# A change to a kernel

A Trainium2 kernel in raw Bass. Each change is traced through the code before it is run; then its result is given, and at the end why.

## The inputs

From the reference program:

~~~python
kernel_name = 'mk_vit_tower_cls_d1_tok_img4096_r4_869221'
~~~

The reference program's inputs, by name, type and shape:

~~~text
x: float32 [32, 128, 64, 2]
cls_tok: float32 [1, 1, 1024]
L0_tok_log_dt: float32 [128]
L0_tok_B: float32 [128, 64, 2]
L0_tok_inv_A_real: float32 [128, 64]
L0_tok_A_imag: float32 [128, 64]
L0_attn_Wq: float32 [1024, 1024]
L0_attn_Wk: float32 [256, 1024]
L0_attn_Wv: float32 [256, 1024]
L0_attn_Wo: float32 [1024, 1024]
L0_ffn_w: float32 [1024, 1024]
L0_ffn_b: float32 [1024]
~~~

## The kernel

This version passes the check below. Parts that the changes do not touch are left out, as marked.

~~~python
from contextlib import ExitStack
from dataclasses import dataclass
import math
from typing import Any
import numpy as np
import concourse.bass as bass
from concourse import mybir
F32 = mybir.dt.float32
F32R = mybir.dt.float32r
BF16 = mybir.dt.bfloat16
I32 = mybir.dt.int32
ALU = mybir.AluOpType
ACT = mybir.ActivationFunctionType
AX = mybir.AxisListType
P = 128
NB = 32
NH = 128
NS = 64
L = 1024
JB = 8
PB = L // JB
HEADS, HKV, DH = 32, 8, 32
GQ = HEADS // HKV
HALVES = HEADS // 16
EC = L // P
KV = HKV * DH
QKV = L + 2 * KV
NBLK = QKV // 512
BK = 512
# ... lines 30 to 73 left out
def number(tile):
    return 2 * tile[0] + tile[1]
def nth(tile):
    return number(tile) + 1
def fixed(tile):
    return isinstance(tile[0], int)
def at(tile, n):
    return fixed(tile) and number(tile) == n
def exists(tile, count):
    return not fixed(tile) or 0 <= number(tile) < count
def has_rows(tile):
    return not fixed(tile) or -1 <= number(tile) < NB
def last_rows(tile):
    return at(tile, -1)
def at_least(eng, sem, value):
    if isinstance(value, int) and value <= 0:
        return
    eng.wait_ge(sem, value)
# ... lines 92 to 177 left out
def mix_stage(nc, ctx, x, log_dt, B, inv_A, A_im, consts, h_dram, sbuf, psum, cst, ident_b, half_c, less_magic, magic,
# ... lines 179 to 181 left out
    def sem(name):
        return ctx.enter_context(nc.semaphore("mix_" + name))
# ... lines 184 to 257 left out
    def gpsimd(pool):
# ... lines 259 to 276 left out
        nc.gpsimd.tensor_tensor(den[:], den[:], te[:], ALU.add).then_inc(den_ready, 1)
# ... lines 278 to 287 left out
    def tensor(pe, between):
# ... lines 289 to 296 left out
        for kind, i in TURNS:
            if kind == "g":
# ... lines 299 to 304 left out
                for q in range(4):
                    part, slot = divmod(4 * i + q, JB)
                    mm = nc.tensor.transpose(g_ps[:, part, slot, :],
                                             dup[:, 4 * i + q].rearrange("h n r -> h (n r)"), ident)
                mm.then_inc(turned, 1)
# ... lines 310 to 320 left out
            if kind == "swap":
                hs = NH // XR
                mm = nc.tensor.matmul(bank[:], swap, c1[:, i * hs:(i + 1) * hs, :].rearrange("p h c -> p (h c)"),
                                      start=True, stop=True)
            elif kind == "x":
                for q in range(4):
                    mm = nc.tensor.transpose(bank[:, q * P:(q + 1) * P],
                                             xin[:, 4 * i + q].rearrange("h n r -> h (n r)"), ident)
            else:
                for q, slot in enumerate((S_DECAY, S_TURN)):
                    mm = nc.tensor.transpose(bank[:, q * P:(q + 1) * P],
                                             dup[:, slot].rearrange("h n r -> h (n r)"), ident)
            mm.then_inc(turned, 1)
        for k in range(NCP):
            pe.wait_ge(powers_ready, k + 1)
            for half in range(2):
                if k > 0:
                    pe.wait_ge(products, 2 * k + half + 1)
                for i in range(PAIRS):
# ... lines 340 to 345 left out
                    for e in range(2):
                        for jj in range(2):
                            h = 2 * i + e
                            slots = slice(jj * (JB // 2), (jj + 1) * (JB // 2))
                            cols = slice((2 * e + jj) * PB, (2 * e + jj + 1) * PB)
                            for term in (m1, m2):
                                mm = nc.tensor.matmul(bank[:, cols],
# ... lines 353 to 355 left out
                    mm.then_inc(rows_ready, 1)
                    if (k, half) == (NCP - 1, 1):
                        between(i)
    def scalar(act, between, load_last_rows):
        def copy_round(r):
# ... lines 361 to 363 left out
            if kind == "x":
                nc.scalar.copy(c1[:, :, 4 * i:4 * i + 4].rearrange("p h c -> p c h"),
                               bank[:].rearrange("p (c h) -> p c h", c=4)).then_inc(turned_out, 1)
            elif kind == "swap":
                hs = NH // XR
                nc.scalar.copy(c2[:, i * hs:(i + 1) * hs, :].rearrange("p h c -> p (h c)"),
                               bank[:]).then_inc(turned_out, 1)
            else:
                nc.scalar.copy(rates[:], bank[:, 0:2 * P].rearrange("p (q h) -> p q h", q=2)).then_inc(turned_out, 1)
        def magnitudes(k, h0, n):
            if h0 == 0:
                at_least(act, rows_ready, 2 * PAIRS * (k - 2))
# ... lines 376 to 380 left out
        def sine(k):
            act.wait_ge(fracs, k + 1)
            at_least(act, powers_ready, k)
# ... lines 384 to 406 left out
        for k in range(NCP):
            for half in range(2):
                if k >= 1:
                    act.wait_ge(rows_stored[half], 16 * JB // 2 * k)
                for i in range(PAIRS):
                    act.wait_ge(rows_ready, unit(k, half, i + 1))
                    nc.scalar.copy(ho[:, half, 2 * i:2 * i + 2, :],
# ... lines 414 to 422 left out
    def vector(v):
# ... lines 424 to 428 left out
        V = nc.vector
# ... lines 430 to 433 left out
        def whole(k):
            v.wait_ge(phases, k + 1)
            at_least(v, fracs, k)
            V.tensor_scalar(kb[:], yb[:, k % 2], MAGIC, -MAGIC, ALU.add, ALU.add).then_inc(wholes, 1)
# ... lines 438 to 442 left out
        link(V.tensor_scalar(tb[:], di[:], 1.0 / (2.0 * math.pi), MAGIC, ALU.mult, ALU.add))
        link(V.tensor_scalar(tb[:], tb[:], -MAGIC, None, ALU.add))
        link(V.scalar_tensor_tensor(ta[:], tb[:], -6.28125, di[:], ALU.mult, ALU.add))
        link(V.scalar_tensor_tensor(ta[:], tb[:], -(2.0 * math.pi - 6.28125), ta[:], ALU.mult, ALU.add))
# ... lines 447 to 452 left out
        for slot in range(1, JB):
            V.tensor_scalar(wj[:, 0, slot - 1, :], turn[:], float(PB * block_of(slot)), 0.25, ALU.mult, ALU.add)
            last = V.tensor_scalar(wj[:, 1, slot - 1, :], turn[:], float(PB * block_of(slot)), None, ALU.mult)
        link(last)
        link(V.tensor_scalar(wk[:], wj[:], MAGIC, -MAGIC, ALU.add, ALU.add))
# ... lines 458 to 460 left out
        for f in (720.0, 120.0, 24.0, 6.0, 2.0, 1.0):
            link(V.scalar_tensor_tensor(em[:], em[:], 1.0 / f, tb[:], ALU.add, ALU.mult))
        for _ in range(6):
            link(V.scalar_tensor_tensor(em[:], em[:], 2.0, em[:], ALU.add, ALU.mult))
# ... lines 465 to 467 left out
        link(V.tensor_scalar(tc[:], tb[:], -1.0, 1.0, ALU.mult, ALU.add))
        link(V.tensor_tensor(tc[:], tc[:], em[:], ALU.mult))
        link(V.tensor_tensor(tc[:], tc[:], tb[:], ALU.subtract))
        link(V.scalar_tensor_tensor(tb[:], em[:], 1.0, s1[:], ALU.add, ALU.mult))
        v.wait_ge(den_ready, 1)
        link(V.reciprocal(den[:], den[:]))
# ... lines 474 to 478 left out
        link(V.tensor_tensor(s2[:], s2[:], tc[:], ALU.add))
        V.scalar_tensor_tensor(s1[:], s1[:], 2.0, den[:], ALU.mult, ALU.mult)
        link(V.scalar_tensor_tensor(s2[:], s2[:], -2.0, den[:], ALU.mult, ALU.mult))
        def times(re, im, t, ar, ai, br, bi, between=lambda: None):
# ... lines 483 to 488 left out
            link(V.tensor_tensor(im, im, t, ALU.add))
        v.wait_ge(phases, 1)
        V.tensor_scalar(kb[:], yb[:, 0], MAGIC, -MAGIC, ALU.add, ALU.add).then_inc(wholes, 1)
# ... lines 492 to 508 left out
        def coefficients(k, half):
            at_least(v, rows_ready, unit(k - 1, half, PAIRS))
# ... lines 511 to 529 left out
        for half in range(2):
# ... lines 531 to 535 left out
        V.tensor_copy(ident_b[:], ident).then_inc(products, 2)
# ... lines 537 to 544 left out
def attention_stage(nc, ctx, cls, h_dram, p_dram, ctx_dram, tail_dram, ml_dram, v0_dram, scale_dram, sbuf, psum, small_sb, cst,
                    ident_b, half_c, less_magic, magic, h_stored, products, rows_out, powers_ready, raw_in, load_w, shared):
    XROUNDS = EC * P // BK
# ... lines 548 to 550 left out
    def sem(name):
        return ctx.enter_context(nc.semaphore("att_" + name))
# ... lines 553 to 556 left out
    cls_sb, w_raw, wq, wq8 = sbuf["cls_sb"], sbuf["w_raw"], sbuf["wq"], sbuf["wq8"]
# ... lines 558 to 563 left out
    ps = [psum[f"att_ps{i}"] for i in range(8)]
    S_BANK = ps[0:4]
    C_BANK = ps[4]
    Y_BANK = ps[5]
# ... lines 568 to 613 left out
    inverse_ready = sem("inverse_ready")
# ... lines 615 to 635 left out
    def x_bank(n, r):
        return C_BANK if r == 1 else Y_BANK
# ... lines 638 to 672 left out
    def load_last_rows(eng, rows, parts):
        eng.wait_ge(rows_out, 8 * NCP)
        for j in parts:
            cols = L // GQ
            eng.dma_start(hbuf[0:NB, 1, j * cols:(j + 1) * cols], rows[NB * j:NB * j + NB]).then_inc(h_end_in, 16)
# ... lines 678 to 682 left out
    def sync(sp, load_ahead):
        def store(b, half):
            sp.wait_ge(ctx_ready, 2 * number(b) + half + 1)
            sp.dma_start(ctx_dram[bass.ds(number(b), 1), :, half * BK:(half + 1) * BK]
# ... lines 687 to 697 left out
        def turn_w(u):
            sp.wait_ge(quantised, u + 1)
            sp.dma_start(wq8[:, :, u * P:(u + 1) * P], wq[:, u % 2, :], transpose=True).then_inc(w_turned[u % 2], 16)
# ... lines 701 to 719 left out
        def body(t):
            c = shifted(t, -2)
            if exists(shifted(t, 2), NB) and fixed(t) and number(t) <= 0:
# ... lines 723 to 765 left out
        for half in range(2):
            sp.wait_ge(h_stored[half], 16 * JB // 2 * NCP)
        iterations(sp, body)
    def gpsimd(pool, lower_ahead):
# ... lines 770 to 773 left out
        def rope_sum(t, blk):
            cols = KV if blk == 0 else BK
# ... lines 776 to 779 left out
            elif blk == 0:
                at_least(pool, k_turned, number(t))
                dst = rsk[:]
            else:
                at_least(pool, q_turned, 2 * number(t) + blk - 1)
                dst = rsq[:]
            G.tensor_tensor(dst, ra[rows, 0:cols], rb[rows, 0:cols], ALU.add
                            ).then_inc(rope_ready, NBLK if last_rows(t) else 1)
        def normalise(n, r):
# ... lines 789 to 791 left out
            cols = slice(r * BK, (r + 1) * BK)
            G.tensor_scalar(xn[:, cols], hbuf[:, n[1], cols], mv[:, 0:1], rstd[:], ALU.subtract, ALU.mult
                            ).then_inc(xn_ready, 1)
        def round_w(u):
            pool.wait_ge(winv_ready, u + 1)
            G.tensor_scalar(w_raw[:, u % 4, :], w_raw[:, u % 4, :], winv[:, u:u + 1], MAGIC, ALU.mult, ALU.add
# ... lines 798 to 800 left out
        def normalise_p(b, g):
            n = STEPS * number(b) + g
            pool.wait_ge(inverse_ready, n + 1)
# ... lines 804 to 814 left out
        def body(t):
# ... lines 816 to 825 left out
            for s in range(STEPS):
                if s == 2 and exists(b, NB):
                    pool.wait_ge(v_stored, nth(b) + 1)
                    if not fixed(b) or number(b) >= 2:
# ... lines 830 to 866 left out
    def pe_round(pe, r):
# ... lines 868 to 879 left out
        bank = ps[r % 4 + (4 if r < R_MIX else 0)]
        for q in range(4):
            src = xn[:, (4 * i + q) * P:(4 * i + q + 1) * P] if kind == "x" else \
                raw[i // EC][:, q, (i % EC) * P:(i % EC + 1) * P]
            mm = nc.tensor.transpose(bank[:, q * P:(q + 1) * P], src, ident)
        mm.then_inc(turned, 1)
    def tensor(pe, turn_wo, project_ahead):
        PARTS = ((xT_hi, w_hi), (xT_hi, w_lo), (xT_lo, w_hi))
        def project(t, n0, n1):
            for n in range(n0, n1):
                blk, r = divmod(n, EC * 3)
                e, part = divmod(r, 3)
                q = NBLK * nth(t) + blk
                bank = PROJ[(t[1] + blk) % 2]
                if r == 0:
                    if not (at(t, 0) and blk == 0):
                        at_least(pe, rot_ready, q - 1)
                    if blk == 2:
                        pe.wait_ge(v_stored, nth(t) + 1)
                    if at(t, 0) and blk == 1:
                        pe.wait_ge(v_stored, 1)
                    if last_rows(t):
                        pe.wait_ge(hi_done, R_MIX + XROUNDS)
                        pe.wait_ge(lo_done, R_MIX + XROUNDS)
                    if at(t, 0) and blk > 0:
                        pe.wait_ge(hi_done, R_ALL - EC * (2 - blk))
                        pe.wait_ge(lo_done, R_ALL - EC * (2 - blk))
                if blk == 0 and r in (0, EC * 3 // 2):
                    half = r // (EC * 3 // 2)
                    pe.wait_ge(x_hi, 2 * nth(t) + half + 1)
                    pe.wait_ge(x_lo, 2 * nth(t) + half + 1)
                x_part, w_part = PARTS[part]
                tok = 0 if blk == 0 and not last_rows(t) else 1
                mm = nc.tensor.matmul(bank[:], x_part[:, t[1], e, tok:tok + P], w_part[blk][:, e, :],
                                      start=(r == 0), stop=(r == EC * 3 - 1))
                if r == EC * 3 - 1:
                    mm.then_inc(projected, NBLK if last_rows(t) else 1)
        def turn_k(t):
            u = number(t)
            pe.wait_ge(rope_ready, NBLK * nth(t) + 1)
            at_least(pe, q_stored, 2 * u)
            pe.wait_ge(x_lo, 2 * nth(t) + 2)
            for a in range(HALVES):
                mm = nc.tensor.transpose(Y_BANK[:, a * P:(a + 1) * P], rsk[:, a * P:(a + 1) * P], ident)
            mm.then_inc(k_turned, 1)
        def turn_q(b, half):
# ... lines 926 to 933 left out
            for q in range(GQ):
                mm = nc.tensor.transpose(Y_BANK[:, q * P:(q + 1) * P], rsq[:, q * P:(q + 1) * P], ident)
            mm.then_inc(q_turned, 1)
        def turn_x(n, r):
            pe.wait_ge(xn_ready, XROUNDS * nth(n) + r + 1)
            at_least(pe, x_lo, 2 * nth(n))
            at_least(pe, k_stored, number(n))
            if r == 1 and exists(shifted(n, -3), NB):
                pe.wait_ge(ctx_ready, 2 * number(shifted(n, -3)) + 1)
            for q in range(4):
                mm = nc.tensor.transpose(x_bank(n, r)[:, q * P:(q + 1) * P],
                                         xn[:, (4 * r + q) * P:(4 * r + q + 1) * P], ident)
            mm.then_inc(x_turned, 1)
        def scores(b, half):
            at_least(pe, masked, STEPS * number(b) + 4 * half)
            pe.wait_ge(q_stored, 2 * number(b) + half + 1)
            pe.wait_ge(k_stored, number(b) + 1)
            for q in range(GQ):
                for j in range(4):
                    rows = slice(DH * j, DH * (j + 1))
                    mm = nc.tensor.matmul(S_BANK[j][:, q * P:(q + 1) * P], qT[rows, half, q, :],
                                          kT[rows, b[1], half, :], start=True, stop=True)
            mm.then_inc(scored, 1)
        def weigh(b, half):
# ... lines 958 to 960 left out
            at_least(pe, ctx_ready, 2 * u + half)
            if half == 1 and exists(shifted(b, 3), NB):
                pe.wait_ge(x_lo, 2 * nth(shifted(b, 3)) + 2)
            for j in range(4):
                g = 4 * half + j
                for q in range(GQ):
                    mm = nc.tensor.matmul(C_BANK[DH * q:DH * (q + 1), j * P:(j + 1) * P],
# ... lines 968 to 970 left out
            mm.then_inc(weighed, 1)
        def body(t):
# ... lines 973 to 976 left out
            for s in range(STEPS):
# ... lines 978 to 981 left out
                if has_rows(t):
                    project(t, min(s * per_step, count), min(s * per_step + ahead, count))
# ... lines 984 to 998 left out
                if has_rows(t):
                    project(t, min(s * per_step + ahead, count), min((s + 1) * per_step, count))
# ... lines 1001 to 1005 left out
    def act_round(act, r):
# ... lines 1007 to 1010 left out
        bank = ps[r % 4 + (4 if r < R_MIX else 0)]
        if kind == "x":
            nc.scalar.copy(xT_hi[:, :, 4 * i:4 * i + 4, 0],
                           bank[:].rearrange("p (c k) -> p c k", c=4)[:, :, 0].unsqueeze(1)
                           .to_broadcast([P, 2, 4])).then_inc(hi_done, 1)
        else:
            nc.scalar.copy(w_hi[i // EC][:, i % EC, :], bank[:]).then_inc(hi_done, 1)
    def scalar(act, copy_wo, upper_ahead, load_wo, load_first):
        def store_k(t):
            act.wait_ge(k_turned, number(t) + 1)
            nc.scalar.copy(kT[:, t[1]], Y_BANK[:, 0:HALVES * P].rearrange("p (a k) -> p a k", a=HALVES)
                           ).then_inc(k_stored, 1)
        def store_q(t, half):
            act.wait_ge(q_turned, 2 * number(t) + half + 1)
            at_least(act, q_saved, 2 * number(t) + half - 1)
            nc.scalar.copy(qT[:, half], Y_BANK[:].rearrange("p (q k) -> p q k", q=GQ)).then_inc(q_stored, 1)
        def exponentials(b, g):
            n = STEPS * number(b) + g
            act.wait_ge(negmax_ready, n + 1)
            at_least(act, p_turned, n - 3)
# ... lines 1031 to 1035 left out
        def split_x(n, r):
            act.wait_ge(x_turned, 2 * nth(n) + r + 1)
            nc.scalar.copy(xT_hi[:, n[1], 4 * r:4 * r + 4, 1:WHOLE],
                           x_bank(n, r)[:].rearrange("p (c k) -> p c k", c=4)).then_inc(x_hi, 1)
        def store_v(t):
            bank = PROJ[t[1]]
            act.wait_ge(rot_ready, NBLK * nth(t) + (NBLK if last_rows(t) else 1))
            if last_rows(t):
                for half in range(2):
                    act.wait_ge(h_stored[half], 16 * JB // 2 * NCP)
                nc.scalar.copy(v_end[0:NB], bank[0:NB, KV:2 * KV]).then_inc(v_stored, 1)
                return
            at_least(act, v_moved, number(t))
            nc.scalar.copy(v_new[:], bank[:, KV:2 * KV]).then_inc(v_stored, 1)
        def context(b, half):
            u = 2 * number(b) + half
            act.wait_ge(weighed, u + 1)
            at_least(act, ctx_stored[half], 16 * number(b))
            at_least(act, ctx_saved, u - 1)
            nc.scalar.copy(ctxo[:, half, :], C_BANK[:]).then_inc(ctx_ready, 1)
        def quantise_w(u):
# ... lines 1057 to 1063 left out
            at_least(act, w_turned[u % 2], 16 * (u // 2))
            nc.scalar.activation(wq[:, u % 2, :], w_raw[:, u % 4, :], ACT.Identity, bias=less_magic[:]
                                 ).then_inc(quantised, 1)
        def body(t):
            b, c, n = shifted(t, -1), shifted(t, -2), shifted(t, 1)
            for s in range(STEPS):
                if s == 0 and exists(shifted(t, 2), NB) and not (fixed(t) and number(t) <= 0):
# ... lines 1071 to 1108 left out
    def vector(v, lower_wo, finish_ahead):
        V = nc.vector
# ... lines 1111 to 1122 left out
        def statistics(n):
# ... lines 1124 to 1129 left out
            for q in range(2):
                V.bn_stats(st[rows, q, :], hbuf[rows, n[1], q * BK:(q + 1) * BK]).then_inc(stats, 1)
# ... lines 1132 to 1135 left out
            V.tensor_scalar(ve[rows], mv[rows, 1:2], 1e-5, None, ALU.add).then_inc(var_ready, 1)
        def normalise_last_rows(n):
# ... lines 1138 to 1140 left out
            for r in range(XROUNDS):
                cols = slice(r * BK, (r + 1) * BK)
                V.tensor_scalar(xn[rows, cols], hbuf[rows, n[1], cols], mv[rows, 0:1], rstd[rows],
# ... lines 1144 to 1150 left out
        def rotate(t, blk):
            n = NBLK * nth(t) + blk
            heads = HKV if blk == 0 else BK // DH
# ... lines 1154 to 1164 left out
            at_least(v, rope_ready, n)
# ... lines 1166 to 1172 left out
        def part_turned(b, g):
            n = STEPS * number(b) + g
            v.wait_ge(p_ready, n + 1)
            at_least(v, p_parted[g % 2], 256 * number(b) + 64 * (g // 2))
# ... lines 1177 to 1181 left out
        def mask(b, g):
            n = STEPS * number(b) + g
            v.wait_ge(scored, 2 * number(b) + g // 4 + 1)
            at_least(v, exp_done, n - 1)
            V.tensor_tensor(sm[:, g % 2], S_BANK[g % 4][:].rearrange("p (q k) -> p q k", q=GQ),
                            cst[:, C_MASK:C_MASK + P].unsqueeze(1).to_broadcast([P, GQ, P]),
                            ALU.add).then_inc(masked, 1)
        def row_maximum(b, g):
            n = STEPS * number(b) + g
            if g == 0 and (not fixed(b) or number(b) >= 2):
# ... lines 1192 to 1195 left out
        def inverse(b, g):
            n = STEPS * number(b) + g
            v.wait_ge(exp_done, n + 1)
            at_least(v, p_ready, n - 1)
            V.reciprocal(ri[:, g % 2, :], ml[:, b[1], 1, heads_of(g)]).then_inc(inverse_ready, 1)
        def scale_w(u):
# ... lines 1202 to 1208 left out
            V.reciprocal(winv[:, u:u + 1], wsc[:, u:u + 1]).then_inc(winv_ready, 1)
# ... lines 1210 to 1249 left out
        def cls_statistics():
            v.wait_ge(cls_in, 16)
            for q in range(2):
                V.bn_stats(st[:, q, :], cls_sb[:, q * BK:(q + 1) * BK]).then_inc(cls_stats, 1)
# ... lines 1254 to 1256 left out
            V.tensor_scalar(ve[:], mv[:, 1:2], 1e-5, None, ALU.add).then_inc(cls_var_ready, 1)
# ... lines 1258 to 1274 left out
def ffn_stage(nc, ctx, bias, h_dram, ctx_dram, tail_dram, v0_dram, scale_dram, ml_dram, out, sbuf, psum, cst, ident_b, half_c,
              small_sb, wo_in, shared, x_turned, scored, rope_ready, xn_ready, exp_done):
    NT = NB + 1
    WO_ROUNDS = 2 * EC
    PER_HALF = 3 * EC
    TURN_COUNT = 16
    def sem(name):
        return ctx.enter_context(nc.semaphore("ffn_" + name))
    wo_raw, wo_hi, wo_lo, wq8 = sbuf["wo_raw"], sbuf["wo_hi"], sbuf["wo_lo"], sbuf["wq8"]
    w_scale, bias_sb, ctx_in = sbuf["w_scale"], sbuf["bias_sb"], sbuf["ctx_in"]
    h_in = [sbuf["h_in0"], sbuf["h_in1"]]
    cT_hi, cT_lo, h1, hb, xn, xr = sbuf["cT_hi"], sbuf["cT_lo"], sbuf["h1"], sbuf["hb"], sbuf["f_xn"], sbuf["xr"]
    ya, yo, xq, xqT, ctxo = sbuf["ya"], sbuf["yo"], sbuf["xq"], sbuf["xqT"], sbuf["ctxo"]
    prod, ctx_end, c_end = sbuf["prod"], sbuf["ctx_end"], sbuf["c_end"]
    q_end, k_end, v_end = sbuf["q_end"], sbuf["k_end"], sbuf["v_end"]
    ml_end, s_end, nm_end, e_end, w_end = sbuf["ml_end"], sbuf["s_end"], sbuf["nm_end"], sbuf["e_end"], sbuf["w_end"]
    st, mv, ve, rstd, gate, xm, xs, xi = small_sb
    ident = cst[:, C_ID:C_ID + P]
    C_BANK = [psum["ffn_c0"], psum["ffn_c1"]]
# ... lines 1294 to 1299 stand in the diff
    wo_lo_done = sem("wo_lo_done")
    scales_in = sem("scales_in")
    bias_in = sem("bias_in")
    ctx_loaded = [sem(f"ctx_loaded{i}") for i in range(2)]
# ... lines 1304 to 1314 left out
    normed = sem("normed")
    max_ready = sem("max_ready")
    scale_ready = sem("scale_ready")
    inverse_ready = sem("inverse_ready")
# ... lines 1319 to 1324 stand in the diff
    out_ready = sem("out_ready")
    last_ready = sem("last_ready")
    out_stored = [sem(f"out_stored{i}") for i in range(2)]
    c_end_turned = sem("c_end_turned")
# ... lines 1329 to 1332 left out
    end_ready = sem("end_ready")
    weighed, masked, p_parted, p_turned = shared["weighed"], shared["masked"], shared["p_parted"], shared["p_turned"]
    ctx_ready = shared["ctx_ready"]
    ctx_stored, ctx_saved, ml_stored = shared["ctx_stored"], shared["ctx_saved"], shared["ml_stored"]
    q_saved = shared["q_saved"]
    rest_out, scales_out, v_stored = shared["rest_out"], shared["scales_out"], shared["v_stored"]
# ... lines 1339 to 1344 stand in the diff
        body((0, 0))
        body((0, 1))
        body((1, 0))
# ... lines 1348 to 1355 left out
    def load_ctx(sp, n):
        if not fixed(n) or number(n) >= 2:
# ... lines 1358 to 1365 left out
    def load_h(sp, n):
        if not fixed(n) or number(n) >= 2:
# ... lines 1368 to 1376 left out
    def load_ahead(sp, i, s):
# ... lines 1378 to 1382 left out
        if (i, s) == (0, 6):
            sp.wait_ge(scored, 2 * NB)
            sp.dma_start(bias_sb[:], bias.rearrange("(a o) -> a o", a=1).to_broadcast([P, L])).then_inc(bias_in, 16)
        if (i, s) == (1, 5):
# ... lines 1387 to 1391 left out
            sp.dma_start(w_scale[:], scale_dram.to_broadcast([P, L])).then_inc(scales_in, 16)
        if (i, s) == (1, 6):
            turn_xq(sp, (0, 1))
    def turn_xq(sp, c):
        if fixed(c) and number(c) < 2:
            sp.wait_ge(xq_ready, number(c) + 1)
        sp.dma_start(xqT[:, c[1]], xq[:, c[1], :], transpose=True).then_inc(xq_turned[c[1]], 16)
    def sync(sp):
        def store(c):
            if last_rows(c):
# ... lines 1402 to 1409 stand in the diff
                             yo[:, c[1], :]).then_inc(out_stored[c[1]], 16)
        def body(t):
            if at(t, NB - 2):
                sp.wait_ge(end_ready, 1)
                sp.dma_start(tail_dram[0:NB], ctx_end[0:NB]).then_inc(rest_out, 16)
            c, n, m = shifted(t, -1), shifted(t, 1), shifted(t, 2)
# ... lines 1416 to 1427 stand in the diff
            if at(t, 2):
                sp.wait_ge(v0_out, 16)
                for q in range(GQ):
# ... lines 1431 to 1437 left out
        for p in range(2):
            sp.wait_ge(out_stored[p], 16 * ((NT + 1 - p) // 2 + (p == NB % 2)))
# ... lines 1440 to 1442 left out
    def lower_ctx(eng, vec, n, r):
        eng.wait_ge(c_hi, 2 * number(n) + r + 1)
        vec.tensor_tensor(cT_lo[:, n[1], 4 * r:4 * r + 4, :].rearrange("p c k -> p (c k)"), turned_ctx(n, r),
                          cT_hi[:, n[1], 4 * r:4 * r + 4, :].rearrange("p c k -> p (c k)").bitcast(F32),
                          ALU.subtract).then_inc(c_lo, 1)
    def lower_ahead(pool, i, s):
        n = {(0, 1): (0, 0), (0, 4): (0, 1), (1, 0): (1, 0)}.get((i, s))
        if n is not None:
            for r in range(2):
                lower_ctx(pool, nc.gpsimd, n, r)
        if (i, s) == (0, 6):
            inverse_deviation(pool, (0, 0))
    def gpsimd(pool):
        def save_last_ctx():
            pool.wait_ge(ctx_ready, 2 * NB)
# ... lines 1458 to 1463 stand in the diff
            if exists(n, NT) and not last_rows(n) and not (fixed(n) and number(n) < AHEAD + 1):
                for r in range(2):
                    lower_ctx(pool, nc.gpsimd, n, r)
# ... lines 1467 to 1474 stand in the diff
                    cols = slice(half * BK, (half + 1) * BK)
                    if half == 0:
# ... lines 1477 to 1493 stand in the diff
        u = number(t)
        for n in range(n0, n1):
            half, r = divmod(n, PER_HALF)
            e, part = divmod(r, 3)
            if n == 0:
                pe.wait_ge(c_hi, 2 * u + 2)
                pe.wait_ge(c_lo, 2 * u + 2)
            if r == 0:
                at_least(pe, resid, 2 * u + half - 1)
            c_part, w_part = PARTS[part]
            mm = nc.tensor.matmul(O_BANK[half][:], c_part[:, t[1], e, :], w_part[:, e, half * BK:(half + 1) * BK],
                                  start=(r == 0), stop=(r == PER_HALF - 1))
            if r == PER_HALF - 1:
                mm.then_inc(out_proj, 1)
    def turn_wo(pe, r, rot_ready, q_stored):
# ... lines 1509 to 1520 left out
        for q in range(4):
            mm = nc.tensor.transpose(WO_BANK[r % 4][:, q * P:(q + 1) * P],
                                     wo_raw[:, 4 * b + q, f * P:(f + 1) * P], ident)
        mm.then_inc(wo_turned, 1)
    def project_ahead(pe, i, s):
# ... lines 1526 to 1530 left out
        if n is not None:
            t, part = divmod(n, 4)
            project(pe, divmod(t, 2), part * PER_HALF // 2, (part + 1) * PER_HALF // 2)
    def copy_wo(act, r):
        b, f = divmod(r, EC)
        act.wait_ge(wo_turned, r + 1)
        nc.scalar.copy(wo_hi[:, f, b * BK:(b + 1) * BK], WO_BANK[r % 4][:]).then_inc(wo_hi_done, 1)
    def lower_wo(v, r):
        b, f = divmod(r, EC)
        v.wait_ge(wo_hi_done, r + 1)
        nc.vector.tensor_tensor(wo_lo[:, f, b * BK:(b + 1) * BK], WO_BANK[r % 4][:],
                                wo_hi[:, f, b * BK:(b + 1) * BK].bitcast(F32), ALU.subtract).then_inc(wo_lo_done, 1)
    def upper_ctx(act, n):
        if not fixed(n) or number(n) >= 2:
# ... lines 1545 to 1547 left out
        for r in range(2):
            if last_rows(n):
                act.wait_ge(c_turned, r + 1)
            nc.scalar.copy(cT_hi[:, n[1], 4 * r:4 * r + 4, :].rearrange("p c k -> p (c k)"),
# ... lines 1552 to 1556 left out
    def tensor(pe):
        def turn_last_rows(n, r):
            pe.wait_ge(ctx_loaded[n[1]], 16 * (n[0] + 1))
            for q in range(4):
                mm = nc.tensor.transpose(C_BANK[r][:, q * P:(q + 1) * P],
                                         ctx_in[:, n[1], (4 * r + q) * P:(4 * r + q + 1) * P], ident)
            mm.then_inc(c_turned, 1)
        def turn_q_end():
            pe.wait_ge(q_saved, 2 * NB)
            for c in range(EC):
                mm = nc.tensor.transpose(C_BANK[c // 4][0:NB, (c % 4) * P:(c % 4 + 1) * P], q_end[:, c, :], ident)
            mm.then_inc(q_end_turned, 1)
        def turn_c_end():
            pe.wait_ge(ctx_saved, 2 * NB)
            pe.wait_ge(end_args, 1)
# ... lines 1572 to 1594 stand in the diff
                turn_q_end()
            if at(t, 3):
                turn_c_end()
        pe.wait_ge(masked, 8 * NB)
# ... lines 1599 to 1601 left out
    def scalar(act):
        def body(t):
            c, n = shifted(t, -1), shifted(t, 1)
            if exists(n, NT) and not last_rows(n) and not (fixed(n) and number(n) < AHEAD):
                upper_ctx(act, n)
            if last_rows(n):
                upper_ctx(act, n)
# ... lines 1609 to 1614 stand in the diff
        u = number(t)
        cols = slice(half * BK, (half + 1) * BK)
        if half == 0:
            v.wait_ge(h_loaded[t[1]], 16 * (t[0] + 1))
            at_least(v, biased, u - 1)
        v.wait_ge(out_proj, 2 * u + half + 1)
        V.tensor_tensor(h1[:, t[1], cols], O_BANK[half][:], h_in[t[1]][:, cols], ALU.add).then_inc(resid, 1)
        v.wait_ge(resid, 2 * u + half + 1)
        V.bn_stats(st[:, half, :], h1[:, t[1], cols]).then_inc(stats, 1)
    def variance(v, t):
        V = nc.vector
# ... lines 1626 to 1630 left out
        V.tensor_scalar(ve[:], mv[:, 1:2], 1e-5, None, ALU.add).then_inc(var_ready, 1)
# ... lines 1632 to 1638 left out
    def vector(v):
        V = nc.vector
        def quantise(t):
            u = number(t)
            v.wait_ge(rstd_ready, u + 1)
            V.tensor_scalar(xn[:], h1[:, t[1], :], mv[:, 0:1], rstd[:], ALU.subtract, ALU.mult).then_inc(normed, 1)
# ... lines 1645 to 1653 stand in the diff
            if not fixed(t) or u >= 2:
                v.wait_ge(xq_turned[t[1]], TURN_COUNT * t[0])
            V.tensor_scalar(xq[:, t[1], :], xr[:], -MAGIC, None, ALU.add).then_inc(xq_ready, 1)
        def scale_out(c, half):
            u = number(c)
            cols = slice(half * BK, (half + 1) * BK)
            if at(c, 0) and half == 0:
                v.wait_ge(scales_in, 16)
# ... lines 1662 to 1676 stand in the diff
        linked = [0]
        def link(ins):
            linked[0] += 1
            ins.then_inc(end_link, 1)
            v.wait_ge(end_link, linked[0])
        def end_scores():
            v.wait_ge(p_turned, 8 * NB)
            v.wait_ge(q_end_turned, 1)
            for a in range(HALVES):
                t = V.tensor_tensor(prod[R, a * BK:(a + 1) * BK].rearrange("p (q r) -> p q r", q=GQ),
# ... lines 1687 to 1689 left out
            link(V.tensor_reduce(s_end[R], prod[R].rearrange("p (h d) -> p h d", d=DH), AX.X, ALU.add))
# ... lines 1691 to 1693 left out
            V.tensor_tensor(w_end[R, 1], nm_end[R], s_end[R], ALU.add).then_inc(end_args, 1)
        def end_weights():
            v.wait_ge(end_exp, 1)
            link(V.tensor_tensor(e_end[R, 0], e_end[R, 0], ml_end[R, 1], ALU.mult))
            link(V.tensor_tensor(s_end[R], e_end[R, 0], e_end[R, 1], ALU.add))
            link(V.reciprocal(s_end[R], s_end[R]))
            link(V.tensor_tensor(w_end[R], e_end[R], s_end[R].unsqueeze(1).to_broadcast([NB, 2, HEADS]), ALU.mult))
            for a in range(HALVES):
                heads = slice(16 * a, 16 * a + 16)
                t = V.tensor_tensor(
                    prod[R, a * BK:(a + 1) * BK].rearrange("p (j q d) -> p j q d", q=GQ, j=4),
# ... lines 1705 to 1709 left out
        def end_context():
            v.wait_ge(c_end_turned, 1)
            for a in range(HALVES):
                heads = slice(16 * a, 16 * a + 16)
                t = V.tensor_tensor(
                    ctx_end[R, a * BK:(a + 1) * BK].rearrange("p (j q d) -> p j q d", q=GQ, j=4),
                    C_BANK[a][R].rearrange("p (j q d) -> p j q d", q=GQ, j=4),
                    w_end[R, 0, heads].rearrange("p (q j) -> p j q", q=GQ).unsqueeze(3)
                    .to_broadcast([NB, 4, GQ, DH]), ALU.mult)
            link(t)
# ... lines 1720 to 1739 stand in the diff
            if at(t, 2):
                end_weights()
            if at(t, 3):
                end_context()
# ... lines 1744 to 1747 left out
def program(nc, x, cls_tok, log_dt, B, inv_A, A_im, Wq, Wk, Wv, Wo, w, bias, consts, out):
# ... lines 1749 to 1755 left out
    with ExitStack() as ctx:
        sbuf = overlaid(nc, ctx, MIX, MIX_LOOP, WEIGHTS, RAW, W_PREP, ATTENTION, WO_RAW, FFN)
        psum = overlaid_banks(
            nc, ctx,
# ... lines 1760 to 1766 stand in the diff
            return ctx.enter_context(nc.semaphore(name))
        cst = sb("cst", (C_KEEP,))
        ident_b = sb("ident_b", (P,), BF16)
        half_c = sb("half_c", (1,))
        less_magic = sb("less_magic", (1,))
        magic = sb("magic", (1,))
# ... lines 1773 to 1779 stand in the diff
        products = sem("mix_products")
        rows_out = sem("mix_rows_out")
        powers_ready = sem("mix_powers_ready")
        shared = {name: sem(name) for name in ("v_stored", "rope_ready", "masked", "p_turned", "weighed",
# ... lines 1784 to 1788 left out
        def load_qkv(sp):
# ... lines 1790 to 1792 left out
            for b in range(1, NBLK):
                for j in range(4):
                    sp.dma_start(sbuf[f"raw{b}"][DH * j:DH * (j + 1)],
                                 Wq[(b - 1) * BK + j * P:(b - 1) * BK + (j + 1) * P, :]
                                 .rearrange("(q d) e -> d q e", d=DH)).then_inc(raw_in[b], 16)
        def load_wo(act, i):
            b, half = divmod(i, 2)
            cols = slice(half * BK, (half + 1) * BK)
            act.dma_start(sbuf["wo_raw"][:, 4 * b:4 * b + 4, cols],
                          Wo[b * BK:(b + 1) * BK, cols].rearrange("(t p) f -> p t f", p=P)).then_inc(wo_in[i], 16)
        def load_w(sp, rows, i):
            return sp.dma_start(rows, w[2 * i * P:2 * (i + 1) * P, :].rearrange("(t p) i -> p t i", p=P))
        mix = mix_stage(nc, ctx, x, log_dt, B, inv_A, A_im, consts, h_dram, sbuf, psum, cst, ident_b, half_c, less_magic, magic,
                        h_stored, products, rows_out, powers_ready, load_qkv)
        att, turn_first, copy_first, load_cls, load_last_rows, x_turned, scored, rope_ready, xn_ready, exp_done = attention_stage(
            nc, ctx, cls_tok, h_dram, p_dram, ctx_dram, tail_dram, ml_dram, v0_dram, scale_dram, sbuf, psum, att_small, cst,
            ident_b, half_c, less_magic, magic, h_stored, products, rows_out, powers_ready, raw_in, load_w, shared)
        ffn, load_first, load_ahead, turn_wo, project_ahead, copy_wo, upper_ahead, lower_wo, finish_ahead, lower_ahead = ffn_stage(
            nc, ctx, bias, h_dram, ctx_dram, tail_dram, v0_dram, scale_dram, ml_dram, out, sbuf, psum, cst, ident_b, half_c,
# ... lines 1812 to 1854 left out
~~~

## The check

Each version is built for the chip and then run in the instruction-level simulator with its race detector on. The run must end, and the outputs must be finite and agree with the reference within bounds. A version can fail by a data race, a semaphore race, a deadlock, NaN or inf, wrong values, a read of memory that it has not written, or a refusal by the build. The simulator fills memory that was never written with NaN and refuses most reads of bytes that still belong to an earlier tile.

## Change 1, to the kernel above

~~~diff
--- before.py
+++ after.py
@@ -1294,6 +1294,8 @@
     Y_BANK = [psum["ffn_y0"], psum["ffn_y1"]]
     O_BANK = [psum["ffn_o0"], psum["ffn_o1"]]
     WO_BANK = [psum["ffn_o0"], psum["ffn_w0"], psum["ffn_w1"], psum["ffn_o1"]]
+    END_BANK = [psum["ffn_w0"], psum["ffn_w1"]]
+    XQ_BANK = psum["ffn_xq"]
     AHEAD = 3
     wo_turned = sem("wo_turned")
     wo_hi_done = sem("wo_hi_done")
@@ -1319,6 +1321,8 @@
     rounded = sem("rounded")
     xq_ready = sem("xq_ready")
     xq_turned = [sem(f"xq_turned{i}") for i in range(2)]
+    end_xq_turned = sem("end_xq_turned")
+    end_xq_stored = sem("end_xq_stored")
     dense = sem("dense")
     scaled = sem("scaled")
     biased = sem("biased")
@@ -1339,6 +1343,14 @@
     v0_out = shared["v0_out"]
     def last_rows(t):
         return at(t, NB)
+    def scale_of(t):
+        return xs[:, 2 if last_rows(t) else t[1], :]
+    def with_bias(t):
+        return prod[:] if last_rows(t) else hb[:, t[1], :]
+    def output_rows(t):
+        return xr[:] if last_rows(t) else yo[:, t[1], :]
+    def dense_bank(t):
+        return END_BANK if at(t, NB - 1) else Y_BANK
     def turned_ctx(n, r):
         return C_BANK[r][:] if last_rows(n) else ctx_in[:, n[1], r * BK:(r + 1) * BK]
     def iterations(eng, body):
@@ -1402,8 +1414,8 @@
                 sp.wait_ge(last_ready, 1)
                 for p in range(2):
                     sp.wait_ge(out_stored[p], 16 * NB // 2)
-                sp.dma_start(out[:, P, :], yo[0:NB, c[1], :]).then_inc(out_stored[c[1]], 16)
-                sp.dma_start(out[:, 0, :], yo[NB:2 * NB, c[1], :]).then_inc(out_stored[c[1]], 16)
+                sp.dma_start(out[:, P, :], output_rows(c)[0:NB]).then_inc(out_stored[c[1]], 16)
+                sp.dma_start(out[:, 0, :], output_rows(c)[NB:2 * NB]).then_inc(out_stored[c[1]], 16)
             else:
                 sp.wait_ge(out_ready, number(c) + 1)
                 sp.dma_start(out[bass.ds(number(c), 1), 1:P + 1, :].rearrange("a t e -> (a t) e"),
@@ -1416,12 +1428,12 @@
             if exists(m, NT) and not (fixed(m) and number(m) < AHEAD + 1):
                 load_ctx(sp, m)
             turned_ahead = fixed(c) and number(c) < 2
-            if exists(c, NT) and not turned_ahead:
+            if exists(c, NT) and not turned_ahead and not last_rows(c):
                 sp.wait_ge(xq_ready, number(c) + 1)
                 sp.wait_ge(dense, 2 * number(c) - 2)
             if exists(n, NT) and not (fixed(n) and number(n) < AHEAD):
                 load_h(sp, n)
-            if exists(c, NT) and not turned_ahead:
+            if exists(c, NT) and not turned_ahead and not last_rows(c):
                 turn_xq(sp, c)
             if exists(shifted(t, -2), NT):
                 store(shifted(t, -2))
@@ -1458,6 +1470,11 @@
             nc.gpsimd.tensor_copy(c_end[:, GQ:2 * GQ, NB - 1:NB],
                                   ctxo[:, 1, :].rearrange("p (q k) -> p q k", q=GQ)[:, :, P - 1:P]
                                   ).then_inc(ctx_saved, 1)
+        def add_up(c):
+            pool.wait_ge(biased, number(c) + 1)
+            pool.wait_ge(scaled, 2 * number(c) + 2)
+            at_least(pool, out_stored[c[1]], 16 * c[0])
+            nc.gpsimd.tensor_tensor(yo[:, c[1], :], ya[:, c[1], :], hb[:, c[1], :], ALU.add).then_inc(out_ready, 1)
         def body(t):
             u = number(t)
             c, n = shifted(t, -1), shifted(t, 1)
@@ -1467,8 +1484,10 @@
             if exists(t, NT):
                 if not at(t, 0):
                     inverse_deviation(pool, t)
-                if not fixed(t) or u >= 2:
+                if (not fixed(t) or u >= 2) and not last_rows(t):
                     pool.wait_ge(out_ready, u - 1)
+                if last_rows(t):
+                    pool.wait_ge(end_ready, 1)
                 if at(t, 0):
                     pool.wait_ge(bias_in, 16)
                 for half in range(2):
@@ -1477,17 +1496,17 @@
                         pool.wait_ge(normed, u + 1)
                     else:
                         pool.wait_ge(xq_ready, u + 1)
-                    done = nc.gpsimd.tensor_tensor(hb[:, t[1], cols], h1[:, t[1], cols], bias_sb[:, cols], ALU.add)
+                    done = nc.gpsimd.tensor_tensor(with_bias(t)[:, cols], h1[:, t[1], cols], bias_sb[:, cols], ALU.add)
                 done.then_inc(biased, 1)
             if at(t, 1):
                 for r in range(2):
                     lower_ctx(pool, nc.gpsimd, (1, 1), r)
                 save_last_ctx()
-            if exists(c, NT) and not last_rows(c):
-                pool.wait_ge(biased, number(c) + 1)
-                pool.wait_ge(scaled, 2 * number(c) + 2)
-                at_least(pool, out_stored[c[1]], 16 * c[0])
-                nc.gpsimd.tensor_tensor(yo[:, c[1], :], ya[:, c[1], :], hb[:, c[1], :], ALU.add).then_inc(out_ready, 1)
+            if at(t, NB):
+                add_up((c[0], 0))
+                add_up(c)
+            elif exists(c, NT) and not last_rows(c) and not at(c, NB - 2):
+                add_up(c)
         iterations(pool, body)
     PARTS = ((cT_hi, wo_hi), (cT_hi, wo_lo), (cT_lo, wo_hi))
     def project(pe, t, n0, n1):
@@ -1572,23 +1591,39 @@
             for c in range(EC):
                 mm = nc.tensor.transpose(C_BANK[c // 4][:, (c % 4) * P:(c % 4 + 1) * P], c_end[:, c, :], ident)
             mm.then_inc(c_end_turned, 1)
+        def turn_last_xq(c):
+            pe.wait_ge(xq_ready, number(c) + 1)
+            for q in range(EC):
+                mm = nc.tensor.transpose(XQ_BANK[:, q // 4, (q % 4) * P:(q % 4 + 1) * P], xq[:, c[1], q * P:(q + 1) * P], ident_b[:])
+                if q % 4 == 3:
+                    mm.then_inc(end_xq_turned, 1)
         def dense_layer(c, half):
             u = number(c)
-            if half == 0:
+            if half == 0 and not last_rows(c):
                 pe.wait_ge(xq_turned[c[1]], TURN_COUNT * (c[0] + 1))
-            at_least(pe, scaled, 2 * u + half - 1)
+            if last_rows(c):
+                pe.wait_ge(scaled, 2 * (NB - 2) + half + 1)
+            elif not at(c, NB - 1):
+                at_least(pe, scaled, 2 * u + half - 1)
             for e in range(EC):
-                mm = nc.tensor.matmul(Y_BANK[half][:], xqT[:, c[1], e, :], wq8[:, e, half * BK:(half + 1) * BK],
+                if last_rows(c) and half == 0 and e % 4 == 0:
+                    pe.wait_ge(end_xq_stored, e // 4 + 1)
+                mm = nc.tensor.matmul(dense_bank(c)[half][:], xqT[:, c[1], e, :], wq8[:, e, half * BK:(half + 1) * BK],
                                       start=(e == 0), stop=(e == EC - 1))
             mm.then_inc(dense, 1)
         def body(t):
             c, n = shifted(t, -1), shifted(t, 1)
-            if exists(t, NT) and not (fixed(t) and number(t) < AHEAD):
-                project(pe, t, 0, 2 * PER_HALF)
             if last_rows(n):
                 turn_last_rows(n, 0)
                 turn_last_rows(n, 1)
-            if exists(c, NT):
+            if exists(t, NT) and not (fixed(t) and number(t) < AHEAD):
+                project(pe, t, 0, 2 * PER_HALF)
+            if at(t, NB):
+                dense_layer((c[0], 0), 0)
+                dense_layer((c[0], 0), 1)
+            if last_rows(c):
+                turn_last_xq(c)
+            if exists(c, NT) and not at(c, NB - 2):
                 dense_layer(c, 0)
                 dense_layer(c, 1)
             if at(t, 0):
@@ -1609,6 +1644,12 @@
             if at(t, 2):
                 act.wait_ge(end_args, 1)
                 nc.scalar.activation(e_end[0:NB], w_end[0:NB], ACT.Exp).then_inc(end_exp, 1)
+            if last_rows(t):
+                act.wait_ge(dense, 2 * (NB - 2) + 2)
+                for r in range(2):
+                    act.wait_ge(end_xq_turned, r + 1)
+                    nc.scalar.copy(xqT[:, t[1], 4 * r:4 * r + 4, :].rearrange("p c k -> p (c k)"),
+                                   XQ_BANK[:, r, 0:BK]).then_inc(end_xq_stored, 1)
         iterations(act, body)
     def residual(v, t, half):
         V = nc.vector
@@ -1645,9 +1686,9 @@
             v.wait_ge(normed, u + 1)
             V.tensor_reduce(xm[:], xn[:], AX.X, ALU.max, apply_absolute_value=True).then_inc(max_ready, 1)
             v.wait_ge(max_ready, u + 1)
-            V.tensor_scalar(xs[:, t[1], :], xm[:], 1.0 / 127.0, 1e-8, ALU.mult, ALU.max).then_inc(scale_ready, 1)
+            V.tensor_scalar(scale_of(t), xm[:], 1.0 / 127.0, 1e-8, ALU.mult, ALU.max).then_inc(scale_ready, 1)
             v.wait_ge(scale_ready, u + 1)
-            V.reciprocal(xi[:], xs[:, t[1], :]).then_inc(inverse_ready, 1)
+            V.reciprocal(xi[:], scale_of(t)).then_inc(inverse_ready, 1)
             v.wait_ge(inverse_ready, u + 1)
             V.tensor_scalar(xr[:], xn[:], xi[:], MAGIC, ALU.mult, ALU.add).then_inc(rounded, 1)
             v.wait_ge(rounded, u + 1)
@@ -1662,15 +1703,14 @@
                 v.wait_ge(weighed, 2 * NB)
             v.wait_ge(dense, 2 * u + half + 1)
             at_least(v, out_ready, u - 1)
-            V.scalar_tensor_tensor(ya[:, c[1], cols], Y_BANK[half][:], xs[:, c[1], :], w_scale[:, cols],
+            V.scalar_tensor_tensor(ya[:, c[1], cols], dense_bank(c)[half][:], scale_of(c), w_scale[:, cols],
                                    ALU.mult, ALU.mult).then_inc(scaled, 1)
         def add_last(c, half):
             u = number(c)
             cols = slice(half * BK, (half + 1) * BK)
             v.wait_ge(biased, u + 1)
             v.wait_ge(scaled, 2 * u + half + 1)
-            v.wait_ge(out_stored[c[1]], 16 * c[0])
-            done = V.tensor_tensor(yo[:, c[1], cols], ya[:, c[1], cols], hb[:, c[1], cols], ALU.add)
+            done = V.tensor_tensor(output_rows(c)[:, cols], ya[:, c[1], cols], with_bias(c)[:, cols], ALU.add)
             if half == 1:
                 done.then_inc(last_ready, 1)
         R = slice(0, NB)
@@ -1720,20 +1760,23 @@
             V.tensor_tensor(ctx_end[R], ctx_end[R], prod[R], ALU.add).then_inc(end_ready, 1)
         def body(t):
             c, n = shifted(t, -1), shifted(t, 1)
+            if last_rows(n):
+                lower_ctx(v, V, n, 0)
+                lower_ctx(v, V, n, 1)
             if exists(t, NT) and not (at(t, 0) or at(t, 1)):
                 residual(v, t, 0)
                 residual(v, t, 1)
             if exists(t, NT) and not at(t, 0):
                 variance(v, t)
-            if last_rows(n):
-                lower_ctx(v, V, n, 0)
-                lower_ctx(v, V, n, 1)
             if exists(t, NT):
                 quantise(t)
+            if at(t, NB):
+                scale_out((c[0], 0), 0)
+                scale_out((c[0], 0), 1)
             if at(t, 2):
                 end_scores()
             for half in range(2):
-                if exists(c, NT):
+                if exists(c, NT) and not at(c, NB - 2):
                     scale_out(c, half)
                 if last_rows(c):
                     add_last(c, half)
@@ -1760,7 +1803,8 @@
             [(f"mix_ps{i}", (BK,), F32) for i in range(4)] + [("mix_g", (2, JB, NH), F32)],
             [(f"att_ps{i}", (BK,), F32) for i in range(8)],
             [("ffn_c0", (BK,), F32), ("ffn_c1", (BK,), F32), ("ffn_y0", (BK,), F32), ("ffn_y1", (BK,), F32),
-             ("ffn_w0", (BK,), F32), ("ffn_w1", (BK,), F32), ("ffn_o0", (BK,), F32), ("ffn_o1", (BK,), F32)])
+             ("ffn_w0", (BK,), F32), ("ffn_w1", (BK,), F32), ("ffn_o0", (BK,), F32), ("ffn_o1", (BK,), F32)],
+            [("ffn_xq", (2, 2 * BK), BF16)])
         def sb(name, shape, dt=F32):
             return ctx.enter_context(nc.sbuf_tensor(name, [P] + list(shape), dt))
         def sem(name):
@@ -1773,7 +1817,7 @@
         att_small = (sb("ml", (2, 2, HEADS)), sb("ri", (2, GQ)), sb("st", (2, 6)), sb("mv", (2,)), sb("ve", (1,)),
                      sb("rstd", (1,)), sb("gate", (1,)), sb("wmax", (EC,)), sb("wsc", (EC,)), sb("winv", (EC,)))
         ffn_small = (sb("ffn_st", (2, 6)), sb("ffn_mv", (2,)), sb("ffn_ve", (1,)), sb("ffn_rstd", (1,)),
-                     sb("ffn_gate", (1,)), sb("xm", (1,)), sb("xs", (2, 1)), sb("xi", (1,)))
+                     sb("ffn_gate", (1,)), sb("xm", (1,)), sb("xs", (3, 1)), sb("xi", (1,)))
         raw_in = [sem(f"raw_in{i}") for i in range(NBLK)]
         wo_in = [sem(f"wo_in{i}") for i in range(4)]
         h_stored = [sem(f"h_stored{i}") for i in range(2)]
~~~

### Trace

1. The hunks in order.
   - Names END_BANK (ffn_w0, ffn_w1) and XQ_BANK.
   - Semaphores end_xq_turned and end_xq_stored.
   - Helpers scale_of, with_bias, output_rows, dense_bank.
   - The sync store of the last tile reads output_rows, and the last tile loses its DMA turn.
   - Pool gains add_up and a wait on end_ready, and writes the last tile's bias sum to `prod`.
   - PE gains turn_last_xq, moves turn_last_rows before project, and defers tile 30's dense layer.
   - Act gains two copies into xqT.
   - Vector uses scale_of, drops an out_stored wait, moves lower_ctx of the last tile, and defers scale_out(30).
   - PSUM gains ffn_xq (2, 1024) BF16, and xs grows to (3, 1).

2. Schedule. NB = 32, NT = 33. Tile 30 is (15,0), 31 is (15,1), 32 is (16,0). At t=31, c=30 is skipped on PE, Vector and Pool. At t=32, `(c[0], 0)` is 30 and then c is 31. At t=33, c=32. Do the skips need fixed tiles? `at` does. The lines of iterations are partly left out, but the existing `at(t, NB - 2)` and `last_rows(n)` already need the bodies from 30 on to be fixed. Each tile gets exactly one dense layer, scale_out and final add.

3. Banks for dense. Tile 30 waits scaled >= 59 and 60, which are scale_out(29) on each half, so Y_BANK is free. Tile 31 goes to END_BANK with no scaled wait. Who read w0 and w1 last? They were used for the WO turns, whose results every later projection consumes, and by attention. Those attention reads end at ctx_ready 64, which reaches PE through save_last_ctx and `pe.wait_ge(ctx_saved, 2 * NB)` at t=3. Tile 32 returns to Y_BANK after `scaled` >= 61 and 62, exactly scale_out(30) on halves 0 and 1. Nothing collides.

4. XQ_BANK. It takes 4096 bytes, two banks; its separate list implies an overlay from bank 0, on ffn_c0 and ffn_c1 (the allocator's lines are left out). Could C_BANK still be read? The last readers are upper_ctx(32) on Act and lower_ctx(32) on Vector. project(32) waits c_hi and c_lo 66 and precedes turn_last_xq on the same PE queue. Row r starts at 2048·r bytes, so Act reads bank 0 while PE writes bank 1, with end_xq_turned incremented at q=3 and q=7. Input, identity and output are all bf16; the Trainium skill's PSUM page says that transposes write the input dtype uncast, and each 128-element run is even and aligned. ident_b is written in the mix stage and has its own allocation. Act's bf16 read of PSUM is legal at element alignment.

5. xqT slot 0. Tile 30's DMA turn fills it, with xq_turned[0] = 256. Dense 30 reads it. Act waits `dense` >= 62 before overwriting it for tile 32. Blocks e 0–3 come from r=0 and 4–7 from r=1; dense(32) waits end_xq_stored 1 at e=0 and 2 at e=4. Layout: xqT[p,e,k] = xq[k,128e+p], the same as the DMA turn. xq slot 0 itself: quantise(32) waits xq_turned[0] >= 16·16 = 256, posted by the turn of tile 30 in sync body 31. That turn needs only xq_ready 31 and dense 58 (tile 28), so deferring tile 30's dense layer does not block it.

6. Lifetimes of small buffers. quantise(32) would overwrite tile 30's scale before scale_out(30); slot 2 of xs prevents this. hb slot 0 still holds tile 30 at t=32, and the bias sum of 32 goes to `prod`, whose last reader is the Vector add that increments end_ready; Pool waits for it. prod is 2·512 columns and is used under its own FFN name. ya slot 0: scale_out(32) waits out_ready 31, which is add_up(30). ya slot 1: scale_out(31) waits out_ready 30, which is add_up(29).

7. xr as output. add_last writes it after `scaled` >= 65. Is the quantise(32) read of xr finished? scale_out(32) waits dense 65, dense(32) follows PE's wait for xq_ready 33, and that is incremented by the very read. The removed out_stored wait protected yo, which add_last no longer touches. Store counts: even slots 16 plus two last stores make 18, as the final wait asks; add_up(30) and add_up(31) each need 15 earlier stores, reached by store(28) and store(29).

8. Deadlock search.
   - Pool at t=32 no longer waits out_ready 31 before add_up(30). It waits xq_ready 33, which Vector gives before scale_out(30).
   - Vector's scale_out(30) needs dense 61 and out_ready 29, and scale_out(31) needs out_ready 30, given in Pool body 30.
   - Dense 31 needs the turn of tile 31 in sync body 32, which needs dense 60 (tile 29).
   - Store(30) comes after that turn and waits out_ready 31.
   - Act at t=32 waits for PE body 33, and PE needs nothing from Act before that except earlier c_hi.
   
   The chain ends.

9. Moved turn_last_rows and lower_ctx. PE in body 31 now waits ctx_loaded[0] >= 272 before project(31). Load 32 is issued in sync body 30; its slot holds tile 30, uppered and lowered in body 29. The guard lines are left out, but nothing printed makes them need project(31).

10. c_lo now deserves care. Pool raises it to 64 with tiles 0–31; Vector adds 65 and 66. Formerly Vector's increments followed residual(31), hence PE's wait for 64. Now could Vector's increments come before Pool's for tile 31, so that project(31) reads unwritten cT_lo? Pool body 30 issues lower_ctx(31) before inverse_deviation(30). Vector's quantise(30) waits `rstd_ready` >= 31, given by that later Pool instruction, and this precedes lower_ctx(32) in Vector body 31. The skill's GPSIMD page gives each core its instructions in order and completion by all eight, so lower_ctx(31) completes first. The value is 64 before Vector adds to it, so no foreign increment can meet PE's wait. cT slot 0 is free because upper_ctx's guard (left out) concerns project(30), and lower_ctx waits c_hi 65.

11. Weighing. The riskiest access is the early lower_ctx with its shared c_lo counter; `v.wait_ge(rstd_ready, u + 1)` of the preceding tile orders it. What remains uncertain is only in unprinted lines: the bank overlay of a BF16 entry, the upper_ctx guard, and how strictly two incrementing engines are judged. The forecast is a pass.

Verdict before the run: it passes the check (chance of passing: 79 in 100).

### Result

The version passed the check. It also gave the right result on a Trainium2 chip.

## Why change 1 passed

A near version failed with a data race:

~~~text
PsumBankConflict: PSUM bank conflict (core 0): Activation READ(ffn_xq) and the earlier PE WRITE(ffn_xq) both use PSUM bank 0, partitions 0-31, and nothing orders them: the earlier instruction is PE instruction #7850 and engine Activation is only synchronized with PE instructions through #7846.
Prior Instruction I-5170 :  PE Matmult out=[dt.bfloat16@ffn_xq_set+896:[[1024, 128], [1, 128]]] in=[dt.bfloat16@ident_b_set:[[128, 128], [1, 128]], dt.bfloat16@xq_set+896:[[2048, 128], [1, 128]]] start_tensor_calc=True stop_tensor_calc=True is_transpose=True tile_size=(128, 128) tile_position=(0, 0)  update:S[ffn_end_xq_turned]++1
[cut]
~~~

From that version to this one:

~~~diff
--- before.py
+++ after.py
@@ -1595,5 +1595,5 @@
             pe.wait_ge(xq_ready, number(c) + 1)
             for q in range(EC):
-                mm = nc.tensor.transpose(XQ_BANK[:, q * P:(q + 1) * P], xq[:, c[1], q * P:(q + 1) * P], ident_b[:])
+                mm = nc.tensor.transpose(XQ_BANK[:, q // 4, (q % 4) * P:(q % 4 + 1) * P], xq[:, c[1], q * P:(q + 1) * P], ident_b[:])
                 if q % 4 == 3:
                     mm.then_inc(end_xq_turned, 1)
@@ -1650,5 +1650,5 @@
                     act.wait_ge(end_xq_turned, r + 1)
                     nc.scalar.copy(xqT[:, t[1], 4 * r:4 * r + 4, :].rearrange("p c k -> p (c k)"),
-                                   XQ_BANK[:, r * BK:(r + 1) * BK]).then_inc(end_xq_stored, 1)
+                                   XQ_BANK[:, r, 0:BK]).then_inc(end_xq_stored, 1)
         iterations(act, body)
     def residual(v, t, half):
@@ -1805,5 +1805,5 @@
             [("ffn_c0", (BK,), F32), ("ffn_c1", (BK,), F32), ("ffn_y0", (BK,), F32), ("ffn_y1", (BK,), F32),
              ("ffn_w0", (BK,), F32), ("ffn_w1", (BK,), F32), ("ffn_o0", (BK,), F32), ("ffn_o1", (BK,), F32)],
-            [("ffn_xq", (2 * BK,), BF16)])
+            [("ffn_xq", (2, 2 * BK), BF16)])
         def sb(name, shape, dt=F32):
             return ctx.enter_context(nc.sbuf_tensor(name, [P] + list(shape), dt))
~~~

The easiest place to break was the bank layout of `XQ_BANK`. `turn_last_xq` increments `end_xq_turned` after q=3 and after q=7, so the scalar engine starts its r=0 copy while PE may still be writing q=4 to 7. That is safe only if those writes go to another bank. `("ffn_xq", (2, 2 * BK), BF16)` gives each row 1024 × 2 = 2048 bytes, one full bank. `XQ_BANK[:, q // 4, ...]` and `XQ_BANK[:, r, 0:BK]` keep each group of four in its own row.

The near version had `(2 * BK,)`, 2048 bytes in all, so both halves lay in bank 0. The message reports exactly this: the Activation read and PE instruction #7850, with Activation synchronized only through #7846. The printed write starts at +896 = 7 × 128, the q=7 transpose; #7846 is likely q=3, four instructions earlier. The columns were disjoint, but the message tests the bank, and the PSUM page states the same rule: two engines on one bank and quadrant collide whatever the addresses.

Against older users of the C banks, PE's `c_hi` and `c_lo` waits for 66 come before the turns. The passing version ran correctly on a chip; the near version on a chip is not run.

The trace in hindsight. Step 4 decided it: with a row pitch of 2048 bytes, the scalar engine reads bank 0 while PE writes bank 1, the exact point on which the near version failed. Step 11 ranked the early `lower_ctx` as riskier, though the near run shows the bank split to be the sharper edge. Steps resting on left-out lines: 3 (the WO-turn waits), 4 (the overlay), 9 (the load guards) and 10 (the body of `inverse_deviation`, the `upper_ctx` guard). The message settles bank 0 as the start of `ffn_xq` in the near version, and the pass settles that the checker accepts both the two-bank overlay and the two engines raising `c_lo`.

To carry over. When a change lets one engine read the first part of a PSUM tile while PE still writes the rest, compute the byte pitch of the parts in the tile's dtype and check that they fall in different 2 KiB banks, since disjoint columns are not enough.
